# A change to a kernel

A Trainium2 kernel in Tile for eight cores. Each change is traced through the code before it is run; then its result is given, and at the end why.

## The inputs

From the reference program:

~~~python
kernel_name = 'mk_seq_postln_d2_jaxref_r8_e1a34d'
~~~

The reference program's inputs, by name, type and shape, before any split over the cores:

~~~text
L0_attn_x: bfloat16 [2, 512, 256]
L0_attn_Wq: bfloat16 [256, 256]
L0_attn_Wk: bfloat16 [256, 256]
L0_attn_Wv: bfloat16 [256, 256]
L0_attn_Wo: bfloat16 [256, 256]
L0_ffn_SU_ug: bfloat16 [256]
L0_ffn_SU_dp: bfloat16 [1024]
L0_ffn_Wscale_ug: bfloat16 [2048]
L0_ffn_Wscale_dp: bfloat16 [256]
L0_ffn_W_up: bfloat16 [1024, 256]
L0_ffn_W_gate: bfloat16 [1024, 256]
L0_ffn_W_down: bfloat16 [256, 1024]
L1_attn_w_qkv: bfloat16 [3072, 256]
L1_attn_w_out: bfloat16 [256, 2048]
L1_attn_q_norm_w: bfloat16 [64]
L1_attn_k_norm_w: bfloat16 [64]
L1_ffn_w_gate: bfloat16 [1024, 256]
L1_ffn_w_up: bfloat16 [1024, 256]
L1_ffn_w_down: bfloat16 [256, 1024]
~~~

## The kernel

This version passes the check below.

~~~python
from contextlib import ExitStack
import numpy as np
import ml_dtypes
from concourse import mybir
import concourse.bass as bass
BF = mybir.dt.bfloat16
F32 = mybir.dt.float32
I32 = mybir.dt.int32
A = mybir.AluOpType
AF = mybir.ActivationFunctionType
X = mybir.AxisListType.X
BOUND = 25.0
def input_shard_spec():
    return {"L0_attn_x": ("core_a", None, None)}
def _hadamard(n):
    h = np.ones((1, 1))
    while h.shape[0] < n:
        h = np.block([[h, h], [h, -h]])
    return h
def _tables():
    p = np.arange(128)
    cols = {}
    cols["ident"] = np.eye(128)
    cols["par"] = None
    cols["cmask"] = None
    cols["sel"] = np.stack([p < 64, p >= 64], 1) * 1.0
    cols["END1"] = np.zeros((128, 0))
    h = _hadamard(128)
    cols["had"] = np.concatenate([h, -h], 1)
    m0 = []
    for c in range(4):
        q = np.arange(32)
        tok = 4 * q + c
        m0.append(np.where(p[:, None] <= tok[None, :], 0.0, -1e30))
    cols["cmask"] = np.concatenate(m0, 1)
    kp, i = np.arange(128)[:, None], np.arange(64)[None, :]
    std = np.where((i < kp) & (kp <= i + 64), 0.0, -1e30)
    first = np.where((64 <= kp) & (kp <= i + 64), 0.0, -1e30)
    cols["wmask"] = np.concatenate([first, std], 1)
    par = ((p // 16) % 2)[:, None]
    cols["par"] = np.concatenate([(1 - par) * 0.25, par * 0.25], 1)
    off, at = {}, 0
    for k, v in cols.items():
        off[k] = (at, v.shape[1])
        at += v.shape[1]
    return np.concatenate(list(cols.values()), 1).astype(ml_dtypes.bfloat16), off
def _rope_rows():
    inv = 1.0 / 10000.0 ** (np.arange(0, 64, 2) / 64.0)
    ang = np.arange(-64, 512)[:, None] * inv[None, :]
    t = np.concatenate([np.cos(ang), np.cos(ang), np.sin(ang), -np.sin(ang)], 1)
    return t.astype(ml_dtypes.bfloat16)
def kernel(tc, ins, outs):
    nc = tc.nc
    with (
        nc.allow_low_precision(reason="bf16 activations"),
        tc.sbuf_pool(name="w", bufs=1) as W,
        tc.sbuf_pool(name="r", bufs=3) as R,
        tc.psum_pool(name="pm", bufs=3) as PM,
        tc.psum_pool(name="pw", bufs=1) as PW,
        ExitStack() as wide,
        tc.manual_schedule(
            engines={
                mybir.EngineType.PE, mybir.EngineType.SP, mybir.EngineType.Pool,
                mybir.EngineType.DVE, mybir.EngineType.Activation,
            }
        ),
    ):
        _body(tc, nc, ins, outs[0], W, R, PM, PW, wide)
def _body(tc, nc, ins, out, W, R, PM, PW, wide):
    V, S, G, PE, SP = nc.vector, nc.scalar, nc.gpsimd, nc.tensor, nc.sync
    groups = [list(range(8))]
    def pm(dt=F32, n=512, name="pm"):
        return PM.tile([128, n], dt, name=name, tag="pm")
    def pb(name="pb"):
        return stage[0].tile([128, 2, 512], F32, name=name, tag="pb")
    def four_banks(pairs):
        wide.close()
        stage[0] = wide.enter_context(tc.psum_pool(name="pb%d" % len(stage), bufs=2 if pairs else 4))
        stage.append(None)
    def single(name="g"):
        return stage[0].tile([128, 512], F32, name=name, tag="g")
    stage = [None]
    four_banks(False)
    wsrc_t = W.tile([128, 512], BF, name="wsrc_t")
    V.memset(wsrc_t[:], 0.0)
    spare = [PW.tile([128, 512], F32, name="wps", tag="wps")]
    def warm(n, cols=512):
        for _ in range(n):
            PE.matmul(spare[-1][:, 0:cols], lhsT=wsrc_t[:, 0:128], rhs=wsrc_t[:, 0:cols], start=True, stop=True)
    x = ins["L0_attn_x"]
    xT = W.tile([128, 2, 512], BF, name="xT")
    SP.dma_start_transpose(out=xT[:], in_=x[0, :, :])
    def wload(key, rows, cols):
        t = W.tile([128, cols // 128, rows], BF, name="T_" + key)
        SP.dma_start_transpose(out=t[:], in_=ins[key][:, :])
        return t
    def row(key, n, name):
        t = W.tile([128, n], BF, name=name)
        G.dma_start(out=t[:], in_=ins[key][:].partition_broadcast(128))
        return t
    tab, off = _tables()
    dtab = nc.inline_tensor(tab)
    n1 = off["END1"][0]
    wk = wload("L0_attn_Wk", 256, 256)
    ct1 = W.tile([128, n1], BF, name="ct1")
    S.dma_start(out=ct1[:], in_=dtab[:, 0:n1])
    wqn = W.tile([128, 2, 256], BF, name="wqn")
    S.dma_start(out=wqn[:], in_=ins["L0_attn_Wq"].rearrange("(o p) i -> p o i", p=128))
    wv = wload("L0_attn_Wv", 256, 256)
    qnw = row("L1_attn_q_norm_w", 64, "qnw")
    knw = row("L1_attn_k_norm_w", 64, "knw")
    rows = W.tile([26, 128], BF, name="rows")
    G.dma_start(out=rows[0:2, :], in_=ins["L0_ffn_SU_ug"].rearrange("(k p) -> k p", p=128))
    G.dma_start(out=rows[2:10, :], in_=ins["L0_ffn_SU_dp"].rearrange("(k p) -> k p", p=128))
    G.dma_start(out=rows[10:26, :], in_=ins["L0_ffn_Wscale_ug"].rearrange("(k p) -> k p", p=128))
    ct2 = W.tile([128, tab.shape[1] - n1], BF, name="ct2")
    S.dma_start(out=ct2[:], in_=dtab[:, n1:])
    wd0 = wload("L0_ffn_W_down", 256, 1024)
    wo = wload("L0_attn_Wo", 256, 256)
    wg0 = wload("L0_ffn_W_gate", 1024, 256)
    wu0 = wload("L0_ffn_W_up", 1024, 256)
    pid_sp = SP.partition_id()
    c_sp = SP.snap(pid_sp % 4)
    dtr = nc.inline_tensor(_rope_rows())
    rtab = W.tile([128, 2, 128], BF, name="rtab")
    SP.dma_start(out=rtab[:, 0, :], in_=dtr[bass.ds(c_sp * 128 + 64, 128), :])
    for hf in range(2):
        SP.dma_start(out=rtab[64 * hf : 64 * hf + 64, 1, :], in_=dtr[bass.ds(c_sp * 128, 64), :])
    wqkv = wload("L1_attn_w_qkv", 3072, 256)
    def C(k):
        a, n = off[k]
        if a < n1:
            return ct1[:, a : a + n]
        return ct2[:, a - n1 : a - n1 + n]
    ident = C("ident")
    hot = W.tile([128, 1], F32, name="hot")
    V.memset(hot[:], 0.0)
    S.activation(hot[:], hot[:], AF.Silu)
    ws_d = row("L0_ffn_Wscale_dp", 256, "ws_d")
    tenth = W.tile([128, 1], F32, name="tenth")
    V.memset(tenth[:], 0.1)
    tiny = W.tile([128, 1], F32, name="tiny")
    V.memset(tiny[:], 1e-6)
    neghalf = W.tile([128, 1], F32, name="neghalf")
    V.memset(neghalf[:], -0.5)
    v1 = W.tile([128, 4, 16, 17], BF, name="v1")
    G.memset(v1[:, :, :, 16:17], 1.0)
    wt = W.tile([128, 4, 16, 128], BF, name="wt")
    for j in range(1, 4):
        G.memset(wt[:, j, :, 0 : 32 * j], 0.0)
    vt = W.tile([128, 2, 8, 65], BF, name="vt")
    G.memset(vt[:, :, :, 64:65].rearrange("p t h o -> p (t h o)"), 1.0)
    x2s = W.tile([128, 8, 2, 48], BF, name="x2s")
    G.memset(x2s[:].rearrange("p s k f -> p (s k f)"), 0.0)
    x2r = W.tile([128, 8, 2, 48], BF, name="x2r")
    pid_v = V.partition_id()
    cpos = V.snap(pid_v % 4)
    mask_at = V.snap((cpos + 3) // 4 * 64 + off["wmask"][0] - n1)
    x2_at = [V.snap((pid_v // 4) * 4)]
    pid_s = S.partition_id()
    x2_at.append(S.snap((pid_s // 4) * 4))
    warm(7)
    wq = W.tile([128, 2, 256], BF, name="wq")
    tp = pm(BF, 512, "wqT")
    for o in range(2):
        for k in range(2):
            PE.transpose(tp[:, 256 * k + 128 * o : 256 * k + 128 * o + 128], wqn[:, o, 128 * k : 128 * k + 128], ident)
    S.copy(wq[:].rearrange("p k o -> p (k o)"), tp[:])
    xq = W.tile([128, 2, 128], BF, name="xq")
    V.tensor_copy(xq[:], xT[:].rearrange("p k (q c) -> p k q c", c=4)[:, :, :, bass.ds(cpos, 1)].rearrange("p k q c -> p k (q c)"))
    cmask = W.tile([128, 4, 32], BF, name="cmask")
    V.tensor_copy(cmask[:], ct1[:, None, bass.ds(cpos * 32 + off["cmask"][0], 32)].to_broadcast((128, 4, 32)))
    par = W.tile([128, 2], F32, name="par")
    V.tensor_copy(par[:], C("par"))
    big = W.tile([1, 2], F32, name="big")
    for i, w in enumerate((qnw, knw)):
        sq = W.tile([1, 64], F32, name="sqw%d" % i)
        V.tensor_tensor(sq[:], w[0:1, :], w[0:1, :], A.mult)
        V.tensor_reduce(big[:, i : i + 1], sq[:], X, A.max)
    flag = W.tile([1, 1], I32, name="flag")
    V.tensor_tensor(big[:, 0:1], big[:, 0:1], big[:, 1:2], A.mult)
    V.tensor_scalar(flag[:], big[:, 0:1], BOUND, None, A.is_gt)
    masks = W.tile([128, 2, 4, 64], BF, name="masks")
    biases = W.tile([128, 4, 2, 512], BF, name="biases")
    kT = W.tile([128, 2, 512], BF, name="kT")
    qbd = W.tile([128, 2, 2, 128], BF, name="qbd")
    kps = []
    for oc in range(2):
        ps = single()[:]
        for k in range(2):
            PE.matmul(ps, lhsT=wk[:, k, 128 * oc : 128 * oc + 128], rhs=xT[:, k, :], start=k == 0, stop=k == 1)
        kps.append(ps)
    evac = (V.tensor_copy, S.copy)
    for oc in range(2):
        evac[oc](kT[:, oc, 0:256], kps[oc][:, 0:256])
    for oc in range(2):
        ps = pm()
        for k in range(2):
            PE.matmul(ps[:, 0:128], lhsT=wq[:, k, 128 * oc : 128 * oc + 128], rhs=xq[:, k, :], start=k == 0, stop=k == 1)
        for e in range(2):
            if oc:
                S.mul(qbd[:, oc, e, :], ps[:, 0:128], par[:, e : e + 1])
            else:
                V.tensor_scalar(qbd[:, oc, e, :], ps[:, 0:128], par[:, e : e + 1], None, A.mult)
    for oc in range(2):
        evac[oc](kT[:, oc, 256:512], kps[oc][:, 256:512])
    vps = {}
    def vproj(half, evacuate):
        if not evacuate:
            ps = vps[half] = pm()
            for t in range(2):
                T = 2 * half + t
                for k in range(2):
                    PE.matmul(ps[:, 256 * t : 256 * t + 256], lhsT=xT[:, k, 128 * T : 128 * T + 128], rhs=wv[:, k, :], start=k == 0, stop=k == 1)
            return
        S.copy(v1[:, 2 * half : 2 * half + 2, :, 0:16].rearrange("p t h d -> p (t h) d"), vps[half][:].rearrange("p (h d) -> p h d", d=16))
    def scores(j, between=lambda: None):
        n = 128 - 32 * j
        for pair in ((0, 2), (1, 3)):
            if pair[0]:
                between()
            tiles = {r: single() for r in pair}
            for r in pair:
                diag = tiles[r][:, 0 : 4 * n].rearrange("p (a q) -> p a q", a=4)[:, :, 0:32]
                PE.matmul(diag, lhsT=ident, rhs=cmask[:], start=True, stop=False, skip_group_check=True)
            for oc in range(2):
                for r in pair:
                    PE.matmul(
                        tiles[r][:, 2 * oc * n : 2 * oc * n + 2 * n],
                        lhsT=kT[32 * r : 32 * r + 32, oc, 128 * j : 128 * j + 128],
                        rhs=qbd[32 * r : 32 * r + 32, oc, :, 32 * j : 128],
                        start=False, stop=True, skip_group_check=True,
                    )
            for r in pair:
                dst = wt[:, j, 4 * r : 4 * r + 4, 32 * j : 128]
                src = tiles[r][:, 0 : 4 * n].rearrange("p (a q) -> p a q", a=4)
                if r < 2:
                    S.activation(dst, src, AF.Relu, bias=tenth[:, 0:1])
                else:
                    V.tensor_scalar(dst, src, 0.1, 0.0, A.add, A.max)
    wdp = W.tile([128, 8, 256], BF, name="wdp")
    had = C("had")
    def columns(eng, i):
        eng.tensor_tensor(wd0[:, i : i + 4, :], wd0[:, i : i + 4, :], ws_d[:, None, :].to_broadcast((128, 4, 256)), A.mult)
    def halves(eng, op):
        i = 0 if op == A.add else 4
        eng.tensor_tensor(wds[:, i : i + 4, :], wd0[:, 0:4, :], wd0[:, 4:8, :], op)
    def quarters(i, op):
        o = i if op == A.add else i + 2
        V.tensor_tensor(wdq[:, o : o + 2, :], wds[:, i : i + 2, :], wds[:, i + 2 : i + 4, :], op)
    wdq = W.tile([128, 8, 256], BF, name="wdq")
    wds = W.tile([128, 8, 256], BF, name="wds")
    def prep(pair):
        ps = single("wps")
        for t in range(2):
            o = 2 * pair + t
            for k in range(2):
                neg = 128 if o & k else 0
                PE.matmul(ps[:, 256 * t : 256 * t + 256], lhsT=had[:, neg : neg + 128], rhs=wdq[:, 2 * (o // 2) + k, :], start=k == 0, stop=k == 1)
        for t in range(2):
            o = 2 * pair + t
            src = ps[:, 256 * t : 256 * t + 256]
            if pair < 3:
                S.mul(wdp[:, o, :], src, s_all[:, o : o + 1])
            else:
                V.tensor_scalar(wdp[:, o, :], src, s_all[:, o : o + 1], None, A.mult)
    rps = pm(BF, 32, "rps")
    PE.transpose(rps[:, 0:26], rows[:], ident[0:26, 0:26])
    cols = W.tile([128, 26], F32, name="cols")
    S.copy(cols[:], rps[:, 0:26])
    su_ug, su_dp, ws_u, ws_g = cols[:, 0:2], cols[:, 2:10], cols[:, 10:18], cols[:, 18:26]
    su16 = W.tile([128, 2], F32, name="su16")
    G.tensor_scalar(su16[:], su_ug, 1.0 / 16, None, A.mult)
    s_all = W.tile([128, 8], F32, name="s_all")
    G.tensor_scalar(s_all[:], ws_u, 1.0 / 32, None, A.mult)
    G.tensor_tensor(s_all[:], s_all[:], su_dp, A.mult)
    columns(G, 0)
    columns(G, 4)
    halves(G, A.subtract)
    had_su = W.tile([128, 3, 128], BF, name="had_su")
    for i, (k, neg) in enumerate(((0, 0), (1, 0), (1, 128))):
        G.tensor_scalar(had_su[:, i, :], had[:, neg : neg + 128], su16[:, k : k + 1], None, A.mult)
    av = pm()
    def mix0(j):
        for h in range(16):
            oc, r, e = h // 8, (h // 2) % 4, h % 2
            PE.matmul(
                av[:, 17 * h : 17 * h + 17], lhsT=wt[:, j, 4 * r + 2 * oc + e, :], rhs=v1[:, j, h, :],
                start=(j == 0 and h == 0), stop=j == 3, skip_group_check=True,
            )
    scores(0)
    vproj(0, False)
    scores(1)
    vproj(0, True)
    vproj(1, False)
    scores(2)
    vproj(1, True)
    mix0(0)
    scores(3, lambda: mix0(1))
    mix0(2)
    mix0(3)
    halves(V, A.add)
    def transpose256(src, name):
        tp = pm(BF, 256, "tp")
        for k in range(2):
            PE.transpose(tp[:, 128 * k : 128 * k + 128], src[:, 128 * k : 128 * k + 128], ident)
        return tp
    def layernorm(y, name, during=lambda: None):
        st = R.tile([128, 6], F32, name="st")
        V.bn_stats(st[:], y)
        ag = R.tile([128, 2], F32, name="ag")
        V.bn_aggr(ag[:], st[:])
        rstd = R.tile([128, 1], F32, name="rstd")
        ve = R.tile([128, 1], F32, name="ve")
        V.tensor_scalar(ve[:], ag[:, 1:2], 1e-5, None, A.add)
        G.tensor_tensor(rstd[:], ve[:], neghalf[:], A.pow)
        xc = R.tile([128, 256], F32, name="xc")
        V.tensor_scalar(xc[:], y, ag[:, 0:1], None, A.subtract)
        during()
        xn = W.tile([128, 256], BF, name=name)
        V.tensor_scalar(xn[:], xc[:], rstd[:, 0:1], None, A.mult)
        return xn
    avv = av[:, 0:272].rearrange("p (h d) -> p h d", d=17)
    den = W.tile([128, 16], F32, name="den")
    V.tensor_scalar(den[:], avv[:, :, 16], 1e-6, None, A.add)
    V.reciprocal(den[:], den[:])
    at = W.tile([128, 16, 16], BF, name="at")
    quarters(0, A.add)
    prep(0)
    V.tensor_tensor(at[:], avv[:, :, 0:16], den[:, :, None].to_broadcast((128, 16, 16)), A.mult)
    tp = transpose256(at[:].rearrange("p h d -> p (h d)"), "atT")
    atT = W.tile([128, 2, 128], BF, name="atT")
    quarters(0, A.subtract)
    V.tensor_copy(atT[:].rearrange("p k q -> p (k q)"), tp[:])
    quarters(4, A.add)
    y = pm()
    PE.matmul(y[:, 0:128], lhsT=xq[:, 0, :], rhs=ident, start=True, stop=False, skip_group_check=True)
    PE.matmul(y[:, 128:256], lhsT=xq[:, 1, :], rhs=ident, start=False, stop=False, skip_group_check=True)
    for k in range(2):
        PE.matmul(y[:, 0:256], lhsT=atT[:, k, :], rhs=wo[:, k, :], start=False, stop=k == 1, skip_group_check=True)
    prep(1)
    prep(2)
    warm(1)
    def during():
        quarters(4, A.subtract)
    x1 = layernorm(y[:, 0:256], "x1", during)
    rq = W.tile([128, 2, 64], BF, name="rq")
    rk = W.tile([128, 2, 12, 64], BF, name="rk")
    def rope_tables():
        for cs in range(2):
            own, ahead = rtab[:, 0, 64 * cs : 64 * cs + 64], rtab[:, 1, 64 * cs : 64 * cs + 64]
            G.tensor_tensor(rq[:, cs, :], own, qnw[:], A.mult)
            G.tensor_tensor(rk[:, cs, 0, :], own, knw[:], A.mult)
            G.tensor_tensor(rk[:, cs, 8, :], ahead, knw[:], A.mult)
            G.tensor_copy(rk[:, cs, 1:8, :], rk[:, cs, 0:1, :].to_broadcast((128, 7, 64)))
            G.tensor_copy(rk[:, cs, 9:12, :], rk[:, cs, 8:9, :].to_broadcast((128, 3, 64)))
    tp = transpose256(x1[:], "x1T")
    x1T = W.tile([128, 2, 128], BF, name="x1T")
    V.tensor_copy(x1T[:].rearrange("p k q -> p (k q)"), tp[:])
    ps = pm()
    for o in range(2):
        for k in range(2):
            PE.matmul(ps[:, 128 * o : 128 * o + 128], lhsT=had_su[:, k + o * k, :], rhs=x1T[:, k, :], start=k == 0, stop=k == 1)
    zT = W.tile([128, 2, 128], BF, name="zT")
    V.tensor_copy(zT[:].rearrange("p k q -> p (k q)"), ps[:, 0:256])
    prep(3)
    rope_tables()
    def set_masks():
        V.tensor_copy(masks[:, 0], ct2[:, None, bass.ds(mask_at, 64)].to_broadcast((128, 4, 64)))
        V.tensor_copy(masks[:, 1], C("wmask")[:, None, 64:128].to_broadcast((128, 4, 64)))
        set_biases(0)
    def set_biases(g):
        V.tensor_copy(biases[:, g], masks[:].rearrange("p t a q -> p (t a q)")[:, None, :].to_broadcast((128, 2, 512)))
    def ffn(wg, wu, wd, rhs, res, is_scaled, name, between):
        h = W.tile([128, 8, 128], BF, name=name)
        y = pm()[:, 0:256]
        PE.matmul(y[:], lhsT=ident, rhs=res[:], start=True, stop=False)
        for half in range(2):
            u = pm()
            gates = []
            for p in range(2):
                g = single()[:, 0:256]
                for i in range(2):
                    o = 128 * (4 * half + 2 * p + i)
                    for k in range(2):
                        PE.matmul(g[:, 128 * i : 128 * i + 128], lhsT=wg[:, k, o : o + 128], rhs=rhs[:, k, :], start=k == 0, stop=k == 1)
                t = R.tile([128, 256], F32, name="silu%d" % p)
                if is_scaled:
                    for i in range(2):
                        n = 4 * half + 2 * p + i
                        S.activation(t[:, 128 * i : 128 * i + 128], g[:, 128 * i : 128 * i + 128], AF.Silu, scale=ws_g[:, n : n + 1])
                else:
                    S.activation(t[:], g, AF.Silu)
                gates.append(t)
            for i in range(4):
                o = 128 * (4 * half + i)
                for k in range(2):
                    PE.matmul(u[:, 128 * i : 128 * i + 128], lhsT=wu[:, k, o : o + 128], rhs=rhs[:, k, :], start=k == 0, stop=k == 1)
            for p in range(2):
                o = 4 * half + 2 * p
                V.tensor_tensor(h[:, o : o + 2, :].rearrange("p a q -> p (a q)"), u[:, 256 * p : 256 * p + 256], gates[p][:], A.mult)
            between(half)
        for k in range(8):
            PE.matmul(y[:], lhsT=h[:, k, :], rhs=wd[:, k, :], start=False, stop=k == 7)
        warm(7)
        return y[:]
    x2a = x2r[:].rearrange("p r k f -> p r (k f)")
    gather = tc.collective(replica_groups=groups, shared_outs=[x2a], sems=1)
    cc = gather.__enter__()
    x2 = layernorm(ffn(wg0, wu0, wdp, zT, x1, True, "h0", lambda half: None), "x2")
    tp = transpose256(x2[:], "x2T")
    S.preload_act_table_set("natural_log_exp_and_others")
    x2v = tp[:].rearrange("p (k c f) -> p c k f", k=2, c=4)
    V.tensor_copy(x2s[:, bass.ds(x2_at[0], 4), :, 16:48], x2v)
    S.copy(x2s[:, bass.ds(x2_at[1] + 1, 3), :, 0:16], x2v[:, 0:3, :, 16:32])
    warm(1)
    cc.remote_dma_broadcast_einops(x2a, x2s[:].rearrange("p s k f -> p s (k f)"), remote_sem=cc.sems[0], rearrange="R p S f -> S p R f")
    unsafe = nc.values_load(flag[:], min_val=0, max_val=1)
    cc.wait_inc(cc.sems[0], 16, acquire=[x2a])
    gather.__exit__(None, None, None)
    set_masks()
    wout = wload("L1_attn_w_out", 256, 2048)
    wg1 = wload("L1_ffn_w_gate", 1024, 256)
    wu1 = wload("L1_ffn_w_up", 1024, 256)
    wd1 = wload("L1_ffn_w_down", 256, 1024)
    OWN, KEYS, VALS = slice(64, 192), 2048, 2560
    def l1_attention():
        warm(6)
        x2c = W.tile([128, 2, 192], BF, name="x2c")
        for k, eng in ((0, V), (1, S)):
            src = x2r[:, bass.ds(x2_at[k], 4), k, :]
            (eng.tensor_copy if eng is V else eng.copy)(x2c[:, k, :].rearrange("p (q c) -> p c q", c=4), src)
        ss = {}
        kq, qs = {}, {}
        qkT = W.tile([128, 4, 704], BF, name="qkT")
        oT = W.tile([128, 4, 4, 2, 64], BF, name="oT")
        sqk = W.tile([128, 4, 192], BF, name="sqk")
        def squares_k():
            for half in range(2):
                ps = single()
                for i in range(2):
                    ch = 2 * half + i
                    for k in range(2):
                        PE.matmul(
                            ps[:, 192 * i : 192 * i + 192], lhsT=wqkv[:, k, KEYS + 128 * ch : KEYS + 128 * ch + 128],
                            rhs=x2c[:, k, :], start=k == 0, stop=k == 1,
                        )
                S.activation(sqk[:, 2 * half : 2 * half + 2, :].rearrange("p b t -> p (b t)"), ps[:, 0:384], AF.Square)
        def squares_q(g):
            ps = single()
            for ch in range(4):
                for k in range(2):
                    o = 512 * g + 128 * ch
                    PE.matmul(ps[:, 128 * ch : 128 * ch + 128], lhsT=wqkv[:, k, o : o + 128], rhs=x2c[:, k, OWN], start=k == 0, stop=k == 1)
            qs[g] = W.tile([128, 4, 128], BF, name="sq%d" % g)
            return lambda: S.activation(qs[g][:].rearrange("p a t -> p (a t)"), ps[:], AF.Square)
        def sums_k(ps):
            sel = C("sel")
            for ch in range(4):
                PE.matmul(ps[:, 2 * ch : 2 * ch + 2], lhsT=sqk[:, ch, OWN], rhs=sel, start=True, stop=True)
            for ch in range(4):
                o = 64 * (ch // 2)
                PE.matmul(ps[o : o + 64, 8 + 2 * (ch % 2) : 10 + 2 * (ch % 2)], lhsT=sqk[:, ch, 0:64], rhs=sel, start=True, stop=True)
        def sums_q(ps, g, at):
            for ch in range(4):
                PE.matmul(ps[:, at + 2 * ch : at + 2 * ch + 2], lhsT=qs[g][:, ch, :], rhs=C("sel"), start=True, stop=True)
        def rsqrt(ps, n, name):
            ln = W.tile([128, n], F32, name="ln" + name)
            rr = W.tile([128, n], F32, name="rr" + name)
            S.activation(ln[:], ps[:, 0:n], AF.Ln, scale=1.0 / 64, bias=tiny[:, 0:1])
            S.activation(rr[:], ln[:], AF.Exp, scale=-0.5)
            return rr
        def proj_k():
            ps = single()
            for k in range(2):
                PE.matmul(ps[:], lhsT=x2c[:, k, OWN], rhs=wqkv[:, k, KEYS : KEYS + 512], start=k == 0, stop=k == 1)
            S.copy(kr[:, 0:8].rearrange("p h d -> p (h d)"), ps[:])
            ps = single()
            for k in range(2):
                for hf in range(2):
                    o = KEYS + 256 * hf
                    PE.matmul(
                        ps[64 * hf : 64 * hf + 64, 0:256], lhsT=x2c[:, k, 0:64], rhs=wqkv[:, k, o : o + 256],
                        start=k == 0, stop=k == 1, skip_group_check=True,
                    )
            S.copy(kr[:, 8:12].rearrange("p h d -> p (h d)"), ps[:, 0:256])
        def rope(src, cos, sin, n, name):
            ta = R.tile([128, n, 64], BF, name="ta" + name)
            tb = R.tile([128, n, 64], BF, name="tb" + name)
            def swapped(hf):
                V.tensor_tensor(tb[:, :, 32 - 32 * hf : 64 - 32 * hf], src[:, :, 32 * hf : 32 * hf + 32], sin[:, :, 32 * hf : 32 * hf + 32], A.mult)
            return ta, tb, [lambda: V.tensor_tensor(ta[:], src, cos, A.mult), lambda: swapped(0), lambda: swapped(1)]
        rq_c, rq_s = (rq[:, i : i + 1, :].to_broadcast((128, 8, 64)) for i in range(2))
        def placed(t):
            return t[:].rearrange("p (b a) h d -> p h a b d", b=2)
        def split(t):
            return t.rearrange("p (h a b) d -> p h a b d", h=2, a=2)
        def proj_q(g):
            ps = pm() if g == 3 else single()
            for k in range(2):
                PE.matmul(ps[:], lhsT=x2c[:, k, OWN], rhs=wqkv[:, k, 512 * g : 512 * g + 512], start=k == 0, stop=k == 1)
            return lambda copy: copy(raw[:, g, :], ps[:])
        def turn(g):
            ps = pm(BF, 704, "tqk")
            ko, qo = kq["k"], kq[g]
            hf = 64 * (g // 2)
            PE.transpose(
                ps[:, 512:576], ko[hf : hf + 64, 8 + 2 * (g % 2) : 10 + 2 * (g % 2), :].rearrange("p h d -> p (h d)"), ident[hf : hf + 64, hf : hf + 64]
            )
            PE.transpose(ps[:, 576:704], ko[:, 2 * g : 2 * g + 2, :].rearrange("p h d -> p (h d)"), ident)
            for s in range(4):
                PE.transpose(ps[:, 128 * s : 128 * s + 128], qo[:, s, :, :].rearrange("p h d -> p (h d)"), ident)
            return lambda: S.copy(qkT[:, g, :], ps[:])
        def values(t):
            ps = single()
            for k in range(2):
                PE.matmul(ps[:], lhsT=x2c[:, k, 64 * t : 64 * t + 128], rhs=wqkv[:, k, VALS : VALS + 512], start=k == 0, stop=k == 1)
            return lambda copy: copy(vt[:, t, :, 0:64], ps[:].rearrange("p (h d) -> p h d", d=64))
        pts, ons, outs1 = {}, {}, {}
        def scores1(g, raw_scores=False):
            tiles = [single(), single()]
            qv = qkT[:, g, 0:512].rearrange("p (s q) -> p s q", s=4)
            for hp in range(2):
                PE.matmul(tiles[hp][:], lhsT=ident, rhs=biases[:, g, hp, :], start=True, stop=False, skip_group_check=True)
            for t in range(2):
                for hp in range(2):
                    part = slice(64 * hp, 64 * hp + 64)
                    PE.matmul(
                        tiles[hp][:, 256 * t : 256 * t + 256], lhsT=qkT[part, g, 512 + 64 * t : 640 + 64 * t], rhs=qv[part, :, 64 * t : 64 * t + 64],
                        start=False, stop=True, skip_group_check=True,
                    )
            if raw_scores:
                return tiles
            pt = R.tile([128, 2, 512], BF, name="pt")
            pts[g] = pt
            def exps():
                for hp in range(2):
                    S.activation(pt[:, hp, :], tiles[hp][:], AF.Exp, scale=0.125)
            return exps
        def mix(g):
            pt = pts.pop(g)
            outs1[g] = tiles = [single(), single()]
            for t in range(2):
                for a in range(4):
                    c = 256 * t + 128 * (a % 2)
                    PE.matmul(tiles[t][:, 65 * a : 65 * a + 65], lhsT=pt[:, a // 2, c : c + 128], rhs=vt[:, t, 2 * g + a // 2, :], start=True, stop=True)
        def norm(g):
            tiles = outs1.pop(g)
            rd = R.tile([128, 2, 4], F32, name="rd")
            on = R.tile([128, 2, 4, 64], BF, name="on")
            ov = [tiles[t][:, 0:260].rearrange("p (a d) -> p a d", d=65) for t in range(2)]
            ops = [lambda t=t: V.reciprocal(rd[:, t], ov[t][:, :, 64]) for t in range(2)]
            ops += [
                lambda t=t: V.tensor_tensor(on[:, t], ov[t][:, :, 0:64], rd[:, t, :, None].to_broadcast((128, 4, 64)), A.mult)
                for t in range(2)
            ]
            if g == 3:
                ops = [ops[0], ops[2], ops[1], ops[3]]
            for op in ops:
                op()
            ons[g] = on
        def back(g):
            on = ons.pop(g)
            for t in range(2):
                if t == 0 or g == 3:
                    tp = pm(BF, 512, "otp")
                for hp in range(2):
                    o = 256 * t + 128 * hp
                    PE.transpose(tp[:, o : o + 128], on[:, t, 2 * hp : 2 * hp + 2, :].rearrange("p a d -> p (a d)"), ident)
                if g == 3:
                    (V.tensor_copy if t else S.copy)(oT[:, g, :, t, :], tp[:, 256 * t : 256 * t + 256].rearrange("p (c q) -> p c q", c=4))
            return lambda: S.copy(oT[:, g].rearrange("p c t q -> p t c q"), tp[:].rearrange("p (t c q) -> p t c q", t=2, c=4))
        def out_proj(g):
            for c in range(4):
                PE.matmul(
                    y, lhsT=oT[:, g, c].rearrange("p t q -> p (t q)"), rhs=wout[:, 4 * g + c, :],
                    start=False, stop=(g == 3 and c == 3), skip_group_check=True,
                )
        def warm2(n):
            for _ in range(n):
                PE.matmul(yy[:, 256:512], lhsT=wsrc_t[:, 0:128], rhs=wsrc_t[:, 0:256], start=False, stop=False, skip_group_check=True)
        tas = {}
        def place(g, rr, engines=(G, G)):
            rv = split(rr[:, :, None].to_broadcast((128, 8, 64)))
            kq[g] = R.tile([128, 4, 2, 64], BF, name="qo")
            for hp in range(2):
                engines[hp].tensor_tensor(placed(kq[g])[:, hp], split(tas[g][:])[:, hp], rv[:, hp], A.mult)
        def rope_q(g):
            tas[g], tb, ops = rope(raw[:, g, :].rearrange("p (h d) -> p h d", d=64), rq_c, rq_s, 8, "q")
            for op in ops:
                op()
            V.tensor_tensor(tas[g][:], tas[g][:], tb[:], A.add)
        raw = W.tile([128, 4, 512], BF, name="raw")
        kr = W.tile([128, 12, 64], BF, name="kr")
        ko = W.tile([128, 12, 64], BF, name="ko")
        kq["k"] = ko
        tak, tbk, ropek = rope(kr[:], rk[:, 0], rk[:, 1], 12, "k")
        def k_scaled(at, n, eng=V):
            eng.tensor_tensor(ko[:, at : at + n], tak[:, at : at + n], rA[:, at : at + n, None].to_broadcast((128, n, 64)), A.mult)
        def scale(src, n):
            square = W.tile([128, n, 64], F32, name="square%d" % n)
            total = W.tile([128, n], F32, name="total%d" % n)
            V.tensor_tensor(square[:], src, src, A.mult)
            V.tensor_reduce(total[:], square[:], X, A.add)
            return rsqrt(total, n, "S%d" % n)
        def minus_maxima():
            proj_k()
            rk12 = scale(kr[:], 12)
            for op in ropek:
                op()
            V.tensor_tensor(tak[:], tak[:], tbk[:], A.add)
            V.tensor_tensor(ko[:], tak[:], rk12[:, :, None].to_broadcast((128, 12, 64)), A.mult)
            for g in range(4):
                proj_q(g)(S.copy)
                rg = scale(raw[:, g, :].rearrange("p (h d) -> p h d", d=64), 8)
                rope_q(g)
                place(g, rg)
                turn(g)()
                for hp, found in enumerate(scores1(g, True)):
                    scaled = R.tile([128, 512], BF, name="scaled")
                    S.copy(scaled[:], found[:])
                    tp = pm(BF, 512, "tsc")
                    for i in range(4):
                        PE.transpose(tp[:, 128 * i : 128 * i + 128], scaled[:, 128 * i : 128 * i + 128], ident)
                    mx = R.tile([128, 4], F32, name="mx")
                    V.tensor_reduce(mx[:], tp[:].rearrange("p (a k) -> p a k", a=4), X, A.max)
                    neg = R.tile([128, 4, 128], BF, name="neg")
                    V.tensor_scalar(neg[:], mx[:, :, None].to_broadcast((128, 4, 128)), -1.0, None, A.mult)
                    ps = single()
                    PE.matmul(ps[:], lhsT=ident, rhs=masks[:].rearrange("p t a q -> p (t a q)"), start=True, stop=False, skip_group_check=True)
                    for i in range(4):
                        PE.matmul(ps[:, 128 * i : 128 * i + 128], lhsT=neg[:, i, :], rhs=ident, start=False, stop=True, skip_group_check=True)
                    S.copy(biases[:, g, hp, :], ps[:])
        for g in range(1, 4):
            set_biases(g)
        with tc.If(unsafe > 0):
            minus_maxima()
        sqt = {g: W.tile([128, 8, 64], BF, name="sqt%d" % g) for g in (2, 3)}
        sums = W.tile([128, 16], F32, name="sums")
        def square(g):
            src = raw[:, g, :].rearrange("p (h d) -> p h d", d=64)
            V.tensor_tensor(sqt[g][:], src, src, A.mult)
            V.tensor_reduce(sums[:, 8 * g - 16 : 8 * g - 8], sqt[g][:], X, A.add)
        copy0 = proj_q(0)
        copy0(S.copy)
        proj_k()
        rope_q(0)
        for op in ropek:
            op()
        V.tensor_tensor(tak[:], tak[:], tbk[:], A.add)
        squares_k()
        squares_q(0)()
        copy1 = proj_q(1)
        copy1(S.copy)
        psA = pm()
        sums_k(psA)
        sums_q(psA, 0, 12)
        rA = rsqrt(psA, 20, "A")
        place(0, rA[:, 12:20], (G, V))
        k_scaled(0, 2)
        k_scaled(8, 2)
        k_scaled(2, 6, G)
        k_scaled(10, 2, G)
        squares_q(1)()
        rope_q(1)
        copy2 = proj_q(2)
        copy2(S.copy)
        square(2)
        psB = pm()
        sums_q(psB, 1, 0)
        rB = rsqrt(psB, 8, "B")
        place(1, rB)
        copy3 = proj_q(3)
        copy3(S.copy)
        square(3)
        rope_q(2)
        t0 = turn(0)
        t0()
        e0 = scores1(0)
        e0()
        t1 = turn(1)
        t1()
        rC = rsqrt(sums, 16, "C")
        place(2, rC[:, 0:8])
        v0 = values(0)
        v1 = values(1)
        v0(S.copy)
        v1(S.copy)
        rope_q(3)
        place(3, rC[:, 8:16])
        for k in range(2):
            PE.matmul(y[:, 128 * k : 128 * k + 128], lhsT=x2c[:, k, OWN], rhs=ident, start=k == 0, stop=False, skip_group_check=True)
        e1 = scores1(1)
        e1()
        mix(0)
        norm(0)
        t2 = turn(2)
        t2()
        e2 = scores1(2)
        e2()
        t3 = turn(3)
        t3()
        b0 = back(0)
        b0()
        mix(1)
        norm(1)
        e3 = scores1(3)
        e3()
        b1 = back(1)
        b1()
        mix(2)
        norm(2)
        out_proj(0)
        mix(3)
        norm(3)
        b2 = back(2)
        b2()
        out_proj(1)
        back(3)
        out_proj(2)
        out_proj(3)
        S.activation(hot[:], hot[:], AF.Silu)
    yy = PW.tile([128, 512], F32, name="l1y", tag="wps")
    spare.append(yy)
    y = yy[:, 0:256]
    l1_attention()
    spare.append(pm(name="wps1"))
    warm(6)
    spare.append(PW.tile([128, 512], F32, name="wps2", tag="wps"))
    x3 = layernorm(y, "x3")
    tp = transpose256(x3[:], "x3T")
    x3T = W.tile([128, 2, 128], BF, name="x3T")
    V.tensor_copy(x3T[:].rearrange("p k q -> p (k q)"), tp[:])
    y = ffn(wg1, wu1, wd1, x3T, x3, False, "h1", lambda half: None)
    fin = W.tile([128, 8, 256], BF, name="fin")
    with tc.collective(replica_groups=groups, shared_outs=[fin[:]], sems=4) as cc:
        x4 = layernorm(y, "x4")
        for i in range(4):
            rows_i = slice(32 * i, 32 * i + 32)
            cc.remote_dma_broadcast_einops(fin[rows_i], x4[rows_i, :], remote_sem=cc.sems[i], repeat="R p f -> S p R f")
        for i in range(4):
            cc.wait_inc(cc.sems[i], 16, acquire=[fin[32 * i : 32 * i + 32]])
    for i in range(4):
        (S if i % 2 else SP).dma_start(
            out=out.rearrange("b (r p) d -> p (b r) d", p=128)[32 * i : 32 * i + 32], in_=fin[32 * i : 32 * i + 32]
        )
~~~

## The check

Each version is built for the chip and then run in the instruction-level simulator with its race detector on. The run must end, and the outputs must be finite and agree with the reference within bounds. A version can fail by a data race, a semaphore race, a deadlock, NaN or inf, wrong values, a read of memory that it has not written, or a refusal by the build. The simulator fills memory that was never written with NaN and refuses most reads of bytes that still belong to an earlier tile. Tile gives a tile its slot at its first write; tiles of one tag take their slots in the order in which the code first writes them, while other ready work may be reordered; a deadlock over slots is found when the kernel is built.

## Change 1, to the kernel above

~~~diff
--- before.py
+++ after.py
@@ -10,6 +10,7 @@
 AF = mybir.ActivationFunctionType
 X = mybir.AxisListType.X
 BOUND = 25.0
+LN_EXP = "natural_log_exp_and_others"
 def input_shard_spec():
     return {"L0_attn_x": ("core_a", None, None)}
 def _hadamard(n):
@@ -135,12 +136,14 @@
     ident = C("ident")
     hot = W.tile([128, 1], F32, name="hot")
     V.memset(hot[:], 0.0)
-    S.activation(hot[:], hot[:], AF.Silu)
+    S.preload_act_table_set(LN_EXP)
     ws_d = row("L0_ffn_Wscale_dp", 256, "ws_d")
     tenth = W.tile([128, 1], F32, name="tenth")
     V.memset(tenth[:], 0.1)
     tiny = W.tile([128, 1], F32, name="tiny")
     V.memset(tiny[:], 1e-6)
+    eps5 = W.tile([128, 1], F32, name="eps5")
+    V.memset(eps5[:], 1e-5)
     neghalf = W.tile([128, 1], F32, name="neghalf")
     V.memset(neghalf[:], -0.5)
     v1 = W.tile([128, 4, 16, 17], BF, name="v1")
@@ -305,15 +308,19 @@
         for k in range(2):
             PE.transpose(tp[:, 128 * k : 128 * k + 128], src[:, 128 * k : 128 * k + 128], ident)
         return tp
-    def layernorm(y, name, during=lambda: None):
+    def layernorm(y, name, during=lambda: None, by_act=True):
         st = R.tile([128, 6], F32, name="st")
         V.bn_stats(st[:], y)
         ag = R.tile([128, 2], F32, name="ag")
         V.bn_aggr(ag[:], st[:])
         rstd = R.tile([128, 1], F32, name="rstd")
         ve = R.tile([128, 1], F32, name="ve")
-        V.tensor_scalar(ve[:], ag[:, 1:2], 1e-5, None, A.add)
-        G.tensor_tensor(rstd[:], ve[:], neghalf[:], A.pow)
+        if by_act:
+            S.activation(ve[:], ag[:, 1:2], AF.Ln, bias=eps5[:, 0:1])
+            S.activation(rstd[:], ve[:], AF.Exp, scale=-0.5)
+        else:
+            V.tensor_scalar(ve[:], ag[:, 1:2], 1e-5, None, A.add)
+            G.tensor_tensor(rstd[:], ve[:], neghalf[:], A.pow)
         xc = R.tile([128, 256], F32, name="xc")
         V.tensor_scalar(xc[:], y, ag[:, 0:1], None, A.subtract)
         during()
@@ -326,7 +333,6 @@
     V.reciprocal(den[:], den[:])
     at = W.tile([128, 16, 16], BF, name="at")
     quarters(0, A.add)
-    prep(0)
     V.tensor_tensor(at[:], avv[:, :, 0:16], den[:, :, None].to_broadcast((128, 16, 16)), A.mult)
     tp = transpose256(at[:].rearrange("p h d -> p (h d)"), "atT")
     atT = W.tile([128, 2, 128], BF, name="atT")
@@ -338,12 +344,13 @@
     PE.matmul(y[:, 128:256], lhsT=xq[:, 1, :], rhs=ident, start=False, stop=False, skip_group_check=True)
     for k in range(2):
         PE.matmul(y[:, 0:256], lhsT=atT[:, k, :], rhs=wo[:, k, :], start=False, stop=k == 1, skip_group_check=True)
+    prep(0)
     prep(1)
     prep(2)
-    warm(1)
     def during():
         quarters(4, A.subtract)
     x1 = layernorm(y[:, 0:256], "x1", during)
+    S.activation(hot[:], hot[:], AF.Silu)
     rq = W.tile([128, 2, 64], BF, name="rq")
     rk = W.tile([128, 2, 12, 64], BF, name="rk")
     def rope_tables():
@@ -407,9 +414,10 @@
     x2a = x2r[:].rearrange("p r k f -> p r (k f)")
     gather = tc.collective(replica_groups=groups, shared_outs=[x2a], sems=1)
     cc = gather.__enter__()
-    x2 = layernorm(ffn(wg0, wu0, wdp, zT, x1, True, "h0", lambda half: None), "x2")
+    y = ffn(wg0, wu0, wdp, zT, x1, True, "h0", lambda half: None)
+    S.preload_act_table_set(LN_EXP)
+    x2 = layernorm(y, "x2")
     tp = transpose256(x2[:], "x2T")
-    S.preload_act_table_set("natural_log_exp_and_others")
     x2v = tp[:].rearrange("p (k c f) -> p c k f", k=2, c=4)
     V.tensor_copy(x2s[:, bass.ds(x2_at[0], 4), :, 16:48], x2v)
     S.copy(x2s[:, bass.ds(x2_at[1] + 1, 3), :, 0:16], x2v[:, 0:3, :, 16:32])
@@ -670,21 +678,21 @@
         sums_q(psB, 1, 0)
         rB = rsqrt(psB, 8, "B")
         place(1, rB)
+        t0 = turn(0)
+        t0()
         copy3 = proj_q(3)
         copy3(S.copy)
         square(3)
         rope_q(2)
-        t0 = turn(0)
-        t0()
         e0 = scores1(0)
         e0()
         t1 = turn(1)
         t1()
         rC = rsqrt(sums, 16, "C")
-        place(2, rC[:, 0:8])
         v0 = values(0)
         v1 = values(1)
-        v0(S.copy)
+        v0(G.tensor_copy)
+        place(2, rC[:, 0:8])
         v1(S.copy)
         rope_q(3)
         place(3, rC[:, 8:16])
@@ -719,7 +727,6 @@
         back(3)
         out_proj(2)
         out_proj(3)
-        S.activation(hot[:], hot[:], AF.Silu)
     yy = PW.tile([128, 512], F32, name="l1y", tag="wps")
     spare.append(yy)
     y = yy[:, 0:256]
@@ -728,13 +735,14 @@
     warm(6)
     spare.append(PW.tile([128, 512], F32, name="wps2", tag="wps"))
     x3 = layernorm(y, "x3")
+    S.activation(hot[:], hot[:], AF.Silu)
     tp = transpose256(x3[:], "x3T")
     x3T = W.tile([128, 2, 128], BF, name="x3T")
     V.tensor_copy(x3T[:].rearrange("p k q -> p (k q)"), tp[:])
     y = ffn(wg1, wu1, wd1, x3T, x3, False, "h1", lambda half: None)
     fin = W.tile([128, 8, 256], BF, name="fin")
     with tc.collective(replica_groups=groups, shared_outs=[fin[:]], sems=4) as cc:
-        x4 = layernorm(y, "x4")
+        x4 = layernorm(y, "x4", by_act=False)
         for i in range(4):
             rows_i = slice(32 * i, 32 * i + 32)
             cc.remote_dma_broadcast_einops(fin[rows_i], x4[rows_i, :], remote_sem=cc.sems[i], repeat="R p f -> S p R f")
~~~

### Trace

1. The diff, in order.
 - `LN_EXP` names a table set.
 - The early `S.activation(hot..., AF.Silu)` becomes `S.preload_act_table_set(LN_EXP)`.
 - New SBUF tile `eps5` [128, 1] F32, set to 1e-5.
 - `layernorm` gains `by_act=True`: rstd from ScalarE `Ln` then `Exp`, in place of `V.tensor_scalar` and `G.tensor_tensor(... A.pow)`.
 - `prep(0)` moves from before `at` to after the `y` matmuls; `warm(1)` there is dropped.
 - A Silu on `hot` follows `x1`.
 - `y = ffn(...)` is split from `layernorm(y, "x2")`, with the preload between them.
 - In `l1_attention`, `turn(0)` moves before `proj_q(3)`, `place(2)` moves after `values(1)`, and `v0(S.copy)` becomes `v0(G.tensor_copy)`.
 - The Silu at the end of `l1_attention` moves to after `x3`. `x4` takes `by_act=False`.

2. The new layernorm path. `S.activation(ve[:], ag[:, 1:2], AF.Ln, bias=eps5[:, 0:1])` gives ln(var + 1e-5); `S.activation(rstd[:], ve[:], AF.Exp, scale=-0.5)` gives exp(-0.5 ln(var + 1e-5)) = (var + 1e-5)^-0.5. That equals the old `pow` with -0.5. `ag` is written by `V.bn_aggr(ag[:], st[:])` just before, and `eps5` by its memset long before the first layernorm, whole tile. All operands are SBUF F32, and ScalarE takes a [128, 1] pointer bias. The variance is nonnegative, so Ln sees at least about 1e-5. Values agree.

3. Does `xn` read `rstd` before the second activation finishes? `V.tensor_scalar(xn[:], xc[:], rstd[:, 0:1], ...)` reads a tile that ScalarE now writes instead of GpSimd. The framework derives the semaphore from the tile access, as it did for GpSimd. Tiles `st`, `ag`, `rstd`, `ve`, `xc` are in `R` with 3 slots; the number of calls is unchanged at four (x1, x2, x3, x4), so the fourth reuses slots whose readers finished long before.

4. Are tables for Ln and Exp active where needed? The first preload covers x1; Relu is filler in every set. After x1 the Silu on `hot` brings the Silu set for `ffn`. After `ffn`, `S.preload_act_table_set(LN_EXP)` comes before the x2 layernorm. `l1_attention` uses Square, Ln, Exp, and x3 follows with Ln and Exp, then Silu for the second `ffn`. For x4 `by_act=False` uses GpSimd. Even with a wrong preload, a load is placed before an activation that needs one, so this bears on time only. `hot` was zeroed by `V.memset(hot[:], 0.0)` and still is, before its first activation.

5. `prep(0)` later. It reads `wdq[:, 2 * (o // 2) + k, :]` for o = 0, 1, so slots 0 and 1 of `wdq`. `quarters(0, A.add)` writes `wdq[:, 0:2]` and still stands before `at`. `prep(1)` reads slots 2, 3, written by `quarters(0, A.subtract)` with o = 2. `prep(2)` reads 4, 5, written by `quarters(4, A.add)`. `prep(3)` reads 6, 7 from `during()`. No slot is read before its writer. Each `prep` takes one tile of tag "g" out of four and releases it after its two `S.mul`. Three in a row fit.

6. PSUM tag "pm" with 3 slots around `prep(0)`: `av` holds one until `at` is computed, then the transpose `tp`, then `y`. `prep` does not touch "pm", so the move does not alter its order. The dropped `warm(1)` wrote only `spare[-1]`, a scratch bank nobody reads. Nothing waited on it.

7. `y = ffn(...)` at that place rebinds `y`. `out_proj` in `l1_attention` reads the free name `y`, which `y = yy[:, 0:256]` sets before `l1_attention()` runs. The name closes.

8. `turn(0)` earlier. It reads `kq["k"]` = `ko` and `kq[0]`. `ko` heads 0..1 and 8..9 come from `k_scaled(0, 2)` and `k_scaled(8, 2)`, both before it; `kq[0]` comes from `place(0, ...)`. Slots of "pm" in order are now psA, psB, tqk0, the `proj_q(3)` tile, tqk1. tqk0 takes the third slot; the `proj_q(3)` tile takes psA's slot, whose readers are in `rsqrt(psA, 20, "A")`, issued before; tqk1 takes psB's, read by `rsqrt(psB, ...)`. No cycle.

9. `place(2)` later: its first reader is `turn(2)`, after `norm(0)`, so it still precedes. "qo" tiles run 0, 1, 2, 3 over 3 slots; number 3 needs number 0 free, whose last reader is `turn(0)`, already issued. `rC` is written before both places. This order holds.

10. The `v0` line. `values(0)` does `ps = single()`, and `single` returns `stage[0].tile([128, 512], F32, name=name, tag="g")`. `stage[0]` is `wide.enter_context(tc.psum_pool(...))`, a PSUM pool. The returned function is `lambda copy: copy(vt[:, t, :, 0:64], ps[:].rearrange("p (h d) -> p h d", d=64))`. With `copy` = `G.tensor_copy`, GpSimd reads 512 F32 columns per partition of a PSUM bank as source. Could a rebinding make `G` something else? `V, S, G, PE, SP = nc.vector, nc.scalar, nc.gpsimd, nc.tensor, nc.sync` fixes it, and no line in `l1_attention` assigns `G`.

11. Is that operand legal? The Trainium skill's PSUM page states that GpSimd has no read and no write port to PSUM and that any GpSimd op with a PSUM operand fails the back end's verifier. Other GpSimd instructions in the file bear this out: `k_scaled(..., G)` reads `tak` and `rA`, both SBUF; `place` reads `tas` and `rr`, SBUF; `rope_tables` reads SBUF. The explicit engine leaves no rerouting to DVE. The fault does not depend on a schedule, and no branch skips the line: `v0(G.tensor_copy)` stands outside `tc.If`.

12. Weighing. The layernorm, table, slot and ordering changes close in steps 2 to 9. The single fault is the GpSimd copy out of PSUM, certain for every input and met when the kernel is built, ahead of any simulation. The forecast is that the build refuses the instruction.

Verdict before the run: the build refuses it (chance of passing: 2 in 100).

### Result

The version was refused by the build.

~~~text
ValueError: I-1115 (InstTensorCopy): ins[0], tensor 'g_1109', is in PSUM, which the Pool engine (nc.gpsimd) cannot read or write, and the compiler refuses it. Issue this instruction on nc.vector or nc.scalar, or give it a tensor in SBUF
~~~

## Trying a fix

Steps 10 and 11 found it. The InstTensorCopy of I-1115 is the copy issued by `v0(G.tensor_copy)`; its `ins[0]`, 'g_1109', is the tag "g" PSUM tile of `values(0)`. The copy must leave GpSimd; VectorE reads PSUM and keeps it off ScalarE, as the change intended.

~~~diff
--- before.py
+++ after.py
@@ -692,5 +692,5 @@
         v0 = values(0)
         v1 = values(1)
-        v0(G.tensor_copy)
+        v0(V.tensor_copy)
         place(2, rC[:, 0:8])
         v1(S.copy)
~~~

VectorE may read the F32 PSUM tile and write BF16 into `vt`. The copy follows `rope_q(2)` and precedes `rope_q(3)`, and its matmuls wait on no later VectorE work. Of the four "g" slots, `scores1(0)` holds two and the two `values` calls take the others; `mix(0)` reuses the latter after both copies. A second fault hidden by the refusal is the remaining risk, and steps 2 to 9 leave it small. Chance of passing: 93 in 100.

The patched version passed the check.

The run confirms that the patched line cures the fault for the check: `vt` receives the copy from an engine that may read PSUM. It adds no order beyond the copy's place among VectorE's instructions. The part of the change given up is the copy on GpSimd. The layernorm, table, slot and ordering hunks passed together, none tested alone, and the patched version was not run on a chip. No other GpSimd instruction in the printed code takes a PSUM operand.

## Why change 1 failed

The deciding rule comes from the message and stands on the Trainium skill's PSUM page too: GpSimd can neither read nor write PSUM. The operand's memory and the engine settle the case, so no schedule avoids it. Before the change the line was `v0(S.copy)`, and ScalarE's access to PSUM protected it.

On a chip. The build refuses this version, so no program exists and nothing reaches a chip.

The trace in hindsight. Steps 10 and 11 decided it and hold: they followed `single` to the PSUM pool and `G` to `nc.gpsimd`. A recount of step 5 (`wdq` slots 0 to 7 in pairs), step 8 (order of the "pm" tiles) and step 9 ("qo" over three slots) agrees with the code. One detail of step 5 is false: not each `prep` ends in two `S.mul`, since `prep(3)` evacuates with `V.tensor_scalar`; what it concludes for the three in a row, pairs 0 to 2, stands. The patched version differs from the failing one only in the copy's engine, so its pass shows that the layernorm, table, slot and ordering changes of steps 2 to 9 together pass the check.

To carry over. When a change moves an instruction to another engine, also through a passed-in function, trace each tile it reads or writes to its pool; a PSUM operand rules out `nc.gpsimd`.
